# Transformer layer: sine/cosine-weighted linear attention followed by a three-layer feed-forward block

A Trainium2 kernel in raw Bass, and a series of changes to it. Each change is traced through the code, then its result is given.

The kernel works on 16 chunks of 512 rows, eight per batch entry, each as four sub-blocks of 128 rows. The first loop normalizes `x`, projects q, k and v, and sums the key-value products of a batch entry in PSUM. Later trips overlap the feed-forward block of chunk f, the attention of chunk f + 1 and, for the first batch entry, the projections of the second. SyncE moves data, TensorE multiplies into the banks `wp`, `acc`, `ffp` and `yp`, ScalarE and VectorE split operands into high and low parts and normalize, and GpSimd forms the sine half of q and adds the residuals through `x1n`, `x1` and `fo`. Each engine follows its own program, and counting semaphores alone order one engine against another.

## The inputs

The reference program's inputs, by name, type and shape:

~~~text
L0_attn_x: float32 [2, 4096, 256]
L0_attn_Wq: float32 [256, 256]
L0_attn_bq: float32 [256]
L0_attn_Wk: float32 [256, 256]
L0_attn_bk: float32 [256]
L0_attn_Wv: float32 [256, 256]
L0_attn_bv: float32 [256]
L0_attn_Wo: float32 [256, 256]
L0_attn_bo: float32 [256]
L0_ffn_k0: bool [512, 1024]
L0_ffn_k1: bool [1024, 1024]
L0_ffn_k2: bool [1024, 256]
L0_ffn_s0: float32 []
L0_ffn_s1: float32 []
L0_ffn_s2: float32 []
~~~

## The kernel

This version passes the check below. Parts that the changes do not touch are left out, as marked.

~~~python
from contextlib import ExitStack
import numpy as np
import concourse.bass as bass
from concourse import mybir
F32 = mybir.dt.float32
F32R = mybir.dt.float32r
F16 = mybir.dt.float16
U8 = mybir.dt.uint8
U32 = mybir.dt.uint32
ALU = mybir.AluOpType
ACT = mybir.ActivationFunctionType
P = 128
B, L, E = 2, 4096, 256
HEADS = 16
HD = E // HEADS
F = 1024
T = 4
CH = T * P
NB = L // CH
NCH = B * NB
KE = E // P
KF = F // P
G = 4
GW = E // G
VW = P + 1
EPS_DEN = 1e-4
EPS_LN = 1e-5
H1_SCALE = 2.0 ** -4
OUT_SCALE = 8.0 / H1_SCALE
def shape_tables():
    idx = (np.float32(np.pi / 2) * np.arange(1, L + 1, dtype=np.float32) / np.float32(L)).astype(np.float32)
    sc = np.stack([np.sin(idx), np.cos(idx)]).astype(np.float32)
    by = sc.reshape(2, NB, P, T)
    rows = np.ascontiguousarray(by.transpose(1, 0, 3, 2)).reshape(NB, 2 * CH)
    cols = np.ascontiguousarray(by.transpose(2, 1, 3, 0)).reshape(P, NB * T * 2)
    ident = np.eye(P, dtype=np.float32)
    r, c = np.arange(P)[:, None] % GW, np.arange(GW)[None, :]
    mask = (r // HD == c // HD).astype(np.float32)
    return rows, cols, ident, mask
def build(nc, x, wq_t, wkv_t, wo_t, bq, bkv, bo, k0, k1, k2, scales, rows_d, cols_d, ident_d, mask_d, out):
    ctx = ExitStack()
    with ctx:
        def sb(name, shape, dt=F32):
            return ctx.enter_context(nc.sbuf_tensor(name, shape, dt))
        def sem(name):
            return ctx.enter_context(nc.semaphore(name))
# ... lines 47 to 99 left out
        h2_lo = sb("h2_lo", [P, KF, CH], F16)
        fo = sb("fo", [P, T, E])
        wq_f = qsc[:, 0, :].rearrange("p (k e) -> p k e", k=KE)
        wo_f = qsc[:, 1, :].rearrange("p (k e) -> p k e", k=KE)
# ... lines 104 to 119 left out
                self.s_d = sem(name + "_d_done")
                self.s_d2 = sem(name + "_d2_done")
                self.s_mean = sem(name + "_mean_done")
                self.s_var = sem(name + "_var_done")
                self.s_std = sem(name + "_std_done")
                self.s_rstd = sem(name + "_rstd_done")
                self.s_nmr = sem(name + "_nmr_done")
        ln_a, ln_o, ln_2, ln_f = Norm("ln_a"), Norm("ln_o"), Norm("ln_2"), Norm("ln_f")
        def bank(name):
            return ctx.enter_context(nc.psum_tensor(name, [P, 512], F32))
        acc = [bank("acc0"), bank("acc1")]
        ffp = [bank("ffp0"), bank("ffp1")]
        yp = [bank("yp0"), bank("yp1")]
        wp = [bank("wp0"), bank("wp1")]
        s_first = sem("first_loads")
        s_late = sem("late_loads")
        s_xa = sem("xa_loaded")
        s_xr = sem("xr_loaded")
        s_rows = sem("pos_rows_loaded")
        s_free = sem("fo_free")
        s_whi = sem("w_hi_ready")
        s_wlo = sem("w_lo_ready")
        s_zero = sem("zero_ready")
        s_poshi = sem("pos_hi_ready")
        s_poslo = sem("pos_lo_ready")
        s_sc = sem("scale_terms")
        s_w0h = sem("w0_halves")
        s_ffw = sem("ffn_weights_ready")
        s_xn = sem("xn_ready")
        s_xtp = sem("xt_in_psum")
        s_xth = sem("xt_hi_ready")
        s_xtl = sem("xt_lo_ready")
        s_qp = sem("q_in_psum")
        s_q = sem("q_kept")
        s_kvp = sem("kv_in_psum")
        s_kv = sem("kv_biased")
        s_hi = sem("kv_hi_ready")
        s_lo = sem("kv_lo_ready")
        s_pc = sem("pos_in_v")
        s_acc = sem("acc_step_done")
        s_accz = sem("acc_closed")
        s_sum = sem("kv_sum_ready")
# ... lines 162 to 164 left out
        s_kvl = sem("kvt_lo_ready")
        s_qs = sem("q_sin_ready")
        s_qc = sem("q_cos_ready")
        s_qh = sem("qsc_hi_ready")
# ... lines 169 to 177 left out
        s_on = sem("o_normed")
        s_x1n = sem("x1n_ready")
        s_x1 = sem("x1_kept")
        s_xn2 = sem("xn2_ready")
# ... lines 182 to 185 left out
        s_hh = sem("h_hi_ready")
        s_hl = sem("h_lo_ready")
        s_yp = sem("y_in_psum")
        s_fc = sem("f_scale_ready")
        s_fo = sem("f_normed")
        s_out = sem("out_ready")
        x_c = x.rearrange("(c p t) e -> c p (t e)", p=P, t=T)
        out_c = out.rearrange("(c p t) e -> c p (t e)", p=P, t=T)
        def pick(ap, i):
            return ap[bass.ds(i, 1)].rearrange("o p f -> (o p) f")
        FIRST_LOADS, LATE_LOADS = 8, 9
        block = ctx.enter_context(nc.Block())
        @block.sync
        def _(sp):
            def load_x(a):
                src = pick(x_c, a)
                sp.wait_ge(s_xn, a * T)
                sp.dma_start(xa[:].rearrange("p t e -> p (t e)"), src).then_inc(s_xa, 16)
            def load_rows(c, pos):
                src = rows_d[bass.ds(pos, 1), :].to_broadcast([P, 2 * CH])
                sp.wait_ge(s_qs, c * G)
                sp.wait_ge(s_qc, c * G)
                sp.dma_start(pos_rows[:].rearrange("p s c -> p (s c)"), src).then_inc(s_rows, 16)
            def load_xr(c):
                src = pick(x_c, c)
                sp.wait_ge(s_x1, c)
                sp.wait_ge(s_xn2, c * T)
                sp.dma_start(x1n[:].rearrange("p t e -> p (t e)"), src).then_inc(s_xr, 16)
            def store(f):
                dst = pick(out_c, f)
                sp.wait_ge(s_out, f + 1)
                sp.dma_start(dst, fo[:].rearrange("p t e -> p (t e)")).then_inc(s_free, 16)
            sp.dma_start(xa[:].rearrange("p t e -> p (t e)"), x_c[0]).then_inc(s_xa, 16)
            sp.dma_start(ident[:], ident_d).then_inc(s_first, 16)
            sp.dma_start(wkv_f, wkv_t.rearrange("(k p) f -> p k f", p=P)).then_inc(s_first, 16)
            sp.dma_start(wq_f, wq_t.rearrange("(k p) f -> p k f", p=P)).then_inc(s_first, 16)
            sp.dma_start(wo_f, wo_t.rearrange("(k p) f -> p k f", p=P)).then_inc(s_first, 16)
            sp.dma_start(bq_col[:], bq.rearrange("(k p) -> p k", p=P), allow_slow_non_contiguous=True).then_inc(s_first, 16)
            sp.dma_start(bkv_row[:], bkv.to_broadcast([P, 2 * E])).then_inc(s_first, 16)
            sp.dma_start(bo_row[:], bo.to_broadcast([P, E])).then_inc(s_first, 16)
            sp.dma_start(pos_cols[:].rearrange("p c t s -> p (c t s)"), cols_d).then_inc(s_first, 16)
            sp.dma_start(mask[:], mask_d).then_inc(s_late, 16)
            for n in range(3):
                sp.dma_start(sv[:, n:n + 1], scales[n].to_broadcast([P, 1]),
                             allow_slow_non_contiguous=True).then_inc(s_late, 16)
            sp.dma_start(k0_u8.bitcast(U32), k0.rearrange("(k p) f -> p k f", p=P)).then_inc(s_late, 16)
            half = KF // 2
            sp.dma_start(k1_u8[:, 0:half].bitcast(U32), k1[0:half * P].rearrange("(k p) f -> p k f", p=P)).then_inc(s_late, 16)
            sp.dma_start(k1_u8[:, half:KF].bitcast(U32), k1[half * P:F].rearrange("(k p) f -> p k f", p=P)).then_inc(s_late, 16)
            sp.dma_start(k2_u8[:, 0:half].bitcast(U32), k2[0:half * P].rearrange("(k p) f -> p k f", p=P)).then_inc(s_late, 16)
            sp.dma_start(k2_u8[:, half:KF].bitcast(U32), k2[half * P:F].rearrange("(k p) f -> p k f", p=P)).then_inc(s_late, 16)
            load_rows(0, 0)
            load_xr(0)
            with sp.Fori(1, NB + 1) as a:
                load_x(a)
            with sp.Fori(0, NB - 1) as f:
                load_rows(f + 1, f + 1)
                load_xr(f + 1)
                load_x(f + (NB + 1))
                store(f)
            load_rows(NB, 0)
            load_xr(NB)
            store(NB - 1)
            with sp.Fori(NB, NCH - 1) as f:
                load_rows(f + 1, f - (NB - 1))
                load_xr(f + 1)
                store(f)
            store(NCH - 1)
            sp.wait_ge(s_free, 16 * (NCH + 1))
        @block.tensor
        def _(pe):
            def mm(dst, lhs, rhs, start, stop):
                return nc.tensor.matmul(dst, lhs, rhs, start=start, stop=stop)
            def passes(dst, pairs, acc_open=False):
                last = None
                n = 0
                for (lh, ll), (rh, rl) in pairs:
                    for u, v in ((lh, rh), (lh, rl), (ll, rh)):
                        last = mm(dst, u, v, n == 0 and not acc_open, n == 3 * len(pairs) - 1 and not acc_open)
                        n += 1
                return last
            def transpose_x(a):
                pe.wait_ge(s_xn, a * T + T)
                for h in range(KE):
                    for t in range(T):
                        last = nc.tensor.transpose(wp[h][:, t * P:(t + 1) * P], xn[:, t, h * P:(h + 1) * P], ident[:])
                    last.then_inc(s_xtp, 1)
            def project_q(a):
                pe.wait_ge(s_xtl, a * KE + KE)
                for h in range(KE):
                    m = slice(h * P, (h + 1) * P)
                    passes(wp[h][:], [((wq_hi[:, k, m], wq_lo[:, k, m]), (xt_hi[:, k, :], xt_lo[:, k, :]))
                                      for k in range(KE)]).then_inc(s_qp, 1)
            def project_kv(a, t):
                if t < 2:
                    pe.wait_ge(s_q, a * KE + t + 1)
                else:
                    pe.wait_ge(s_kv, a * T + t - 1)
                m = slice(t * P, (t + 1) * P)
                passes(wp[t % 2][:], [((xt_hi[:, k, m], xt_lo[:, k, m]), (wkv_hi[:, k, :], wkv_lo[:, k, :]))
                                      for k in range(KE)]).then_inc(s_kvp, 1)
            def sum_kv(a, t):
                pe.wait_ge(s_lo, (a * T + t + 1) * 3)
                pe.wait_ge(s_pc, (a * T + t + 1) * 2)
                b = t % 2
                for h in range(KE):
                    m = slice(h * P, (h + 1) * P)
                    last = passes(acc[h][:, 0:2 * VW], [((k_hi[:, b, m], k_lo[:, b, m]),
                                  (v_hi[:, b, h].rearrange("p s c -> p (s c)"),
                                   v_lo[:, b, h].rearrange("p s c -> p (s c)")))], acc_open=True)
                last.then_inc(s_acc, 1)
            def open_acc():
                for h in range(KE):
                    mm(acc[h][:, 0:2 * VW], zero_l[:], wkv_hi[:, 0, 0:2 * VW], True, False)
            def close_acc():
                for h in range(KE):
                    last = mm(acc[h][:, 0:2 * VW], zero_l[:], wkv_hi[:, 0, 0:2 * VW], False, True)
                last.then_inc(s_accz, 1)
            def attend(c, g):
                pe.wait_ge(s_ql, c * G + g + 1)
                if g >= 2:
                    pe.wait_ge(s_att, c * G + g - 1)
                passes(wp[g % 2][:], [((kvt_hi[:, g, :], kvt_lo[:, g, :]), (qsc_hi[:, g, :], qsc_lo[:, g, :]))]
                       ).then_inc(s_atp, 1)
            def project_o(c):
                pe.wait_ge(s_atl, c * KE + KE)
                for t in range(T):
                    m = slice(t * P, (t + 1) * P)
                    last = passes(wp[t // 2][:, (t % 2) * E:(t % 2 + 1) * E],
                                  [((att_hi[:, k, m], att_lo[:, k, m]), (wo_hi[:, k, :], wo_lo[:, k, :]))
                                   for k in range(KE)])
                    if t % 2:
                        last.then_inc(s_op, 1)
            def transpose_x2(c):
                pe.wait_ge(s_xn2, c * T + T)
                for h in range(KE):
                    for t in range(T):
                        last = nc.tensor.transpose(wp[h][:, t * P:(t + 1) * P], ob[:, t, h * P:(h + 1) * P], ident[:])
                    last.then_inc(s_x2p, 1)
            def hidden(f, n, w, hi, lo, kn):
                j = n % KF
                if n >= 2:
                    pe.wait_ge(s_hl, f * 2 * KF + n - 1)
                m = slice(j * P, (j + 1) * P)
                for k in range(kn):
                    mm(ffp[n % 2][:], w[:, k, m], hi[:, k, :], k == 0, False)
                    last = mm(ffp[n % 2][:], w[:, k, m], lo[:, k, :], False, k == kn - 1)
                last.then_inc(s_hp, 1)
            def layer0(f):
                pe.wait_ge(s_x2l, f * KE + KE)
                for j in range(KF):
                    hidden(f, j, w0, x2_hi, x2_lo, KE)
            def layer1(f, j):
                if j == 0:
                    pe.wait_ge(s_hl, f * 2 * KF + KF)
                hidden(f, KF + j, w1, h1_hi, h1_lo, KF)
            def layer2(f, t):
                if t == 0:
                    pe.wait_ge(s_hl, (f + 1) * 2 * KF)
                m = slice(t * P, (t + 1) * P)
                dst = yp[t // 2][:, (t % 2) * E:(t % 2 + 1) * E]
                for k in range(KF):
                    mm(dst, h2_hi[:, k, m], w2[:, k, :], k == 0, False)
                    last = mm(dst, h2_lo[:, k, m], w2[:, k, :], False, k == KF - 1)
                last.then_inc(s_yp, 1)
            pe.wait_ge(s_first, 16 * FIRST_LOADS)
            transpose_x(0)
            pe.wait_ge(s_wlo, 3)
            pe.wait_ge(s_zero, 1)
            open_acc()
            with pe.Fori(0, NB) as a:
                project_q(a)
                project_kv(a, 0)
                project_kv(a, 1)
                sum_kv(a, 0)
                project_kv(a, 2)
                sum_kv(a, 1)
                project_kv(a, 3)
                pe.wait_ge(s_kv, a * T + T)
# ... lines 365 to 412 left out
            f = NB - 1
            c, a = NB, NCH - 1
            layer0(f)
            project_q(a)
# ... lines 417 to 428 left out
            for j in range(3, KF):
                layer1(f, j)
                if j == 4:
                    pe.wait_ge(s_kvl, 2)
                    pe.wait_ge(s_kv, NCH * T)
                    attend(c, 0)
                    attend(c, 1)
# ... lines 436 to 442 left out
            transpose_x2(c)
            with pe.Fori(NB, NCH - 1) as f:
                c = f + 1
                layer0(f)
# ... lines 447 to 457 left out
                for t in range(T):
                    layer2(f, t)
            f = NCH - 1
            layer0(f)
            for j in range(KF):
                layer1(f, j)
            for t in range(T):
                layer2(f, t)
        @block.scalar
        def _(act):
            def std(ln, n, scale=1.0 / E):
                act.wait_ge(ln.s_var, n + 1)
                nc.scalar.activation(ln.std[:], ln.var[:], ACT.Sqrt, bias=eps_col[:], scale=scale
                                     ).then_inc(ln.s_std, 1)
            def split_x(a):
                for h in range(KE):
                    act.wait_ge(s_xtp, a * KE + h + 1)
                    nc.scalar.activation(xt_hi[:, h, :], wp[h][:], ACT.Copy).then_inc(s_xth, 1)
            def keep_q(a, pos):
                for h in range(KE):
                    act.wait_ge(s_qp, a * KE + h + 1)
                    nc.scalar.activation(q_all[:, h, bass.ds(pos * CH, CH)], wp[h][:], ACT.Relu,
                                         bias=bq_col[:, h:h + 1]).then_inc(s_q, 1)
            def split_kv(a, t, pos):
                b = t % 2
                act.wait_ge(s_kv, a * T + t + 1)
                if t >= 2:
                    act.wait_ge(s_acc, a * T + t - 1)
                nc.scalar.activation(k_hi[:, b, :], kv[:, b, 0:E], ACT.Relu).then_inc(s_hi, 1)
                v = kv[:, b, E:2 * E].rearrange("p (h c) -> p h c", h=KE)
                for s in range(2):
                    at = pos_cols[:, bass.ds(pos, 1), t, s:s + 1].rearrange("p o s -> p (o s)")
                    nc.scalar.activation(v_hi[:, b, :, s, 0:P], v, ACT.Copy, scale=at).then_inc(s_hi, 1)
            def split_q(c):
                for g in range(G):
                    act.wait_ge(s_qs, c * G + g + 1)
                    act.wait_ge(s_qc, c * G + g + 1)
                    if g == 0:
                        act.wait_ge(s_atp, c * G)
                    nc.scalar.activation(qsc_hi[:, g, :], qsc[:, g, :], ACT.Copy).then_inc(s_qh, 1)
            def split_att(c, k):
                act.wait_ge(s_att, c * G + 2 * k + 2)
                act.wait_ge(s_op, c * 2)
                nc.scalar.activation(att_hi[:, k, :], att[:, k, :], ACT.Copy).then_inc(s_ath, 1)
            def split_x2(c):
                for h in range(KE):
                    act.wait_ge(s_x2p, c * KE + h + 1)
                    nc.scalar.activation(x2_hi[:, h, :], wp[h][:], ACT.Copy).then_inc(s_x2h, 1)
            def hidden(f, n):
                act.wait_ge(s_hp, f * 2 * KF + n + 1)
                dst = (h1_hi if n < KF else h2_hi)[:, n % KF, :]
                nc.scalar.activation(dst, ffp[n % 2][:], ACT.Relu).then_inc(s_hh, 1)
            def layer0(f):
                for n in range(KF):
                    hidden(f, n)
            def keep_x1(f):
                act.wait_ge(s_x1n, f + 1)
                if isinstance(f, int) and f == NCH - 1:
                    act.wait_ge(s_out, f)
                nc.scalar.copy(x1[:], x1n[:]).then_inc(s_x1, 1)
            def norm_y(f):
                act.wait_ge(ln_f.s_nmr, f + 1)
                act.wait_ge(s_free, f * 16 + 16)
                for t in range(T):
                    nc.scalar.activation(fo[:, t, :], yp[t // 2][:, (t % 2) * E:(t % 2 + 1) * E], ACT.Identity,
                                         bias=ln_f.nmr[:, t:t + 1], scale=ln_f.std[:, t:t + 1]).then_inc(s_fo, 1)
            act.sem_inc(s_free, 16)
            act.wait_ge(s_zero, 2)
            act.wait_ge(s_first, 16 * FIRST_LOADS)
            std(ln_a, 0)
            nc.scalar.activation(wkv_hi[:], wkv_f, ACT.Copy).then_inc(s_whi, 1)
            nc.scalar.activation(wq_hi[:], wq_f, ACT.Copy).then_inc(s_whi, 1)
            split_x(0)
            nc.scalar.activation(wo_hi[:], wo_f, ACT.Copy).then_inc(s_whi, 1)
            with act.Fori(0, NB) as a:
                keep_q(a, a)
                split_kv(a, 0, a)
                split_kv(a, 1, a)
                std(ln_a, a + 1)
                split_kv(a, 2, a)
                split_kv(a, 3, a)
                split_x(a + 1)
            split_q(0)
            split_att(0, 0)
            split_att(0, 1)
            std(ln_o, 0)
            std(ln_2, 0)
            split_x2(0)
            with act.Fori(0, NB - 1) as f:
                c, a, pos = f + 1, f + NB, f
                layer0(f)
                split_q(c)
                keep_x1(f)
                hidden(f, 8)
                split_att(c, 0)
                hidden(f, 9)
                split_att(c, 1)
                hidden(f, 10)
                std(ln_o, c)
                keep_q(a, pos)
                hidden(f, 11)
                split_kv(a, 0, pos)
                hidden(f, 12)
                split_kv(a, 1, pos)
                std(ln_2, c)
                std(ln_a, a + 1)
                hidden(f, 13)
                split_kv(a, 2, pos)
                hidden(f, 14)
                split_kv(a, 3, pos)
                split_x2(c)
                hidden(f, 15)
                split_x(a + 1)
                std(ln_f, f, ocs[:, 2:3])
                norm_y(f)
            f = NB - 1
            c, a, pos = NB, NCH - 1, NB - 1
            layer0(f)
            keep_q(a, pos)
            split_kv(a, 0, pos)
            hidden(f, 8)
            split_kv(a, 1, pos)
            hidden(f, 9)
            split_kv(a, 2, pos)
            split_kv(a, 3, pos)
            hidden(f, 10)
            hidden(f, 11)
            split_q(c)
            keep_x1(f)
            hidden(f, 12)
            split_att(c, 0)
            hidden(f, 13)
            split_att(c, 1)
            hidden(f, 14)
            hidden(f, 15)
            std(ln_o, c)
            std(ln_2, c)
            std(ln_f, f, ocs[:, 2:3])
            norm_y(f)
            split_x2(c)
            with act.Fori(NB, NCH - 1) as f:
                c = f + 1
                layer0(f)
                split_q(c)
                keep_x1(f)
                hidden(f, 8)
                split_att(c, 0)
                hidden(f, 9)
                split_att(c, 1)
                hidden(f, 10)
                std(ln_o, c)
                hidden(f, 11)
                hidden(f, 12)
                std(ln_2, c)
                hidden(f, 13)
                hidden(f, 14)
                split_x2(c)
                hidden(f, 15)
                std(ln_f, f, ocs[:, 2:3])
                norm_y(f)
            f = NCH - 1
            keep_x1(f)
            for n in range(2 * KF):
                hidden(f, n)
# ... lines 622 to 624 left out
        def _(dve):
            def low(dst, src, hi, sign_op=None, scalar=0.0):
                return nc.vector.scalar_tensor_tensor(out=dst, in0=src, scalar=scalar, in1=hi,
                                                      op0=sign_op, op1=ALU.subtract)
            def stats(ln, n, tiles, free=None):
                for t in range(T):
                    if free is not None:
                        free(t)
                    nc.vector.bn_stats(ln.stats[:, t, :], tiles[t]).then_inc(ln.s_stats, 1)
                dve.wait_ge(ln.s_stats, n * T + T)
                even, odd = ln.stats[:, :, 1], ln.stats[:, :, 4]
                nc.vector.tensor_tensor(ln.d[:, 1, :], even, odd, ALU.subtract).then_inc(ln.s_d, 1)
                nc.vector.tensor_tensor(ln.d[:, 0, :], even, odd, ALU.add).then_inc(ln.s_d, 1)
                nc.vector.tensor_tensor(ln.d[:, 2, :], ln.stats[:, :, 2], ln.stats[:, :, 5], ALU.add
                                        ).then_inc(ln.s_d, 1)
                dve.wait_ge(ln.s_d, n * 3 + 3)
                nc.vector.tensor_tensor(ln.d[:, 3, :], ln.d[:, 1, :], ln.d[:, 1, :], ALU.mult).then_inc(ln.s_d2, 1)
                nc.vector.tensor_scalar(ln.mean[:], ln.d[:, 0, :], 0.5, None, ALU.mult).then_inc(ln.s_mean, 1)
                dve.wait_ge(ln.s_d2, n + 1)
                nc.vector.scalar_tensor_tensor(out=ln.var[:], in0=ln.d[:, 3, :], scalar=E / 4.0, in1=ln.d[:, 2, :],
                                               op0=ALU.mult, op1=ALU.add).then_inc(ln.s_var, 1)
            def rstd(ln, n):
                dve.wait_ge(ln.s_std, n + 1)
                nc.vector.reciprocal(ln.rstd[:], ln.std[:]).then_inc(ln.s_rstd, 1)
                dve.wait_ge(ln.s_rstd, n + 1)
                dve.wait_ge(ln.s_mean, n + 1)
            def norm_tiles(ln, dst, src, done):
                for t in range(T):
                    nc.vector.tensor_scalar(dst[:, t, :], src[:, t, :], ln.mean[:, t:t + 1], ln.rstd[:, t:t + 1],
                                            ALU.subtract, ALU.mult).then_inc(done, 1)
            def norm_x_stats(a):
                dve.wait_ge(s_xa, a * 16 + 16)
                stats(ln_a, a, [xa[:, t, :] for t in range(T)])
            def norm_x(a):
                rstd(ln_a, a)
                dve.wait_ge(s_xtp, a * KE)
                norm_tiles(ln_a, xn, xa, s_xn)
            def split_x(a):
                for h in range(KE):
                    dve.wait_ge(s_xth, a * KE + h + 1)
                    nc.vector.tensor_tensor(xt_lo[:, h, :], wp[h][:], xt_hi[:, h, :].bitcast(F32), ALU.subtract
                                            ).then_inc(s_xtl, 1)
            def bias_kv(a, t):
                b = t % 2
                dve.wait_ge(s_kvp, a * T + t + 1)
                nc.vector.tensor_tensor(kv[:, b, :], wp[b][:], bkv_row[:], ALU.add).then_inc(s_kv, 1)
            def split_kv(a, t, pos):
                b = t % 2
                dve.wait_ge(s_hi, (a * T + t + 1) * 3)
                low(k_lo[:, b, :], kv[:, b, 0:E], k_hi[:, b, :].bitcast(F32), ALU.max).then_inc(s_lo, 1)
                v = kv[:, b, E:2 * E].rearrange("p (h c) -> p h c", h=KE)
                for s in range(2):
                    at = pos_cols[:, bass.ds(pos, 1), t, s:s + 1].rearrange("p o s -> p (o s)")
                    low(v_lo[:, b, :, s, 0:P], v, v_hi[:, b, :, s, 0:P].bitcast(F32), ALU.mult, at
                        ).then_inc(s_lo, 1)
            def head_matrices(b):
# ... lines 681 to 685 left out
                for g in range(G):
# ... lines 687 to 690 left out
                    for s in range(2):
                        o0 = r0 if s == 0 else GW - r0
                        dst = slice(o0, o0 + GW)
                        nc.vector.tensor_tensor(kvt[dst, g, num], kv_sum[src, h, s, r0:r0 + GW], mask[src, :],
                                                ALU.mult).then_inc(s_kvt, 1)
                        nc.vector.tensor_scalar(kvt[dst, g, dn], mask[src, :], kv_sum[src, h, s, P:P + 1], None,
                                                ALU.mult).then_inc(s_kvt, 1)
                dve.wait_ge(s_kvt, (b + 1) * 4 * G)
# ... lines 699 to 702 left out
            def q_cos(c, pos):
                dve.wait_ge(s_rows, c * 16 + 16)
                dve.wait_ge(s_ql, c * G)
                for g in range(G):
                    r0 = (g % 2) * GW
                    nc.vector.tensor_tensor(qsc[GW - r0:2 * GW - r0, g, :],
                                            q_all[r0:r0 + GW, g // 2, bass.ds(pos * CH, CH)],
                                            pos_rows[r0:r0 + GW, 1, :], ALU.mult).then_inc(s_qc, 1)
            def split_q(c):
                for g in range(G):
                    dve.wait_ge(s_qh, c * G + g + 1)
                    nc.vector.tensor_tensor(qsc_lo[:, g, :], qsc[:, g, :], qsc_hi[:, g, :].bitcast(F32),
                                            ALU.subtract).then_inc(s_ql, 1)
            def divide(c, k):
                for g in (2 * k, 2 * k + 1):
                    r0 = (g % 2) * GW
                    dve.wait_ge(s_atp, c * G + g + 1)
                    nc.vector.tensor_scalar(att[r0:r0 + GW, k, :], wp[g % 2][GW - r0:2 * GW - r0, :], EPS_DEN, None,
                                            ALU.max).then_inc(s_den, 1)
                dve.wait_ge(s_den, c * G + 2 * k + 2)
# ... lines 723 to 728 left out
            def split_att(c, k):
                dve.wait_ge(s_ath, c * KE + k + 1)
                nc.vector.tensor_tensor(att_lo[:, k, :], att[:, k, :], att_hi[:, k, :].bitcast(F32),
                                        ALU.subtract).then_inc(s_atl, 1)
            def bias_o(c):
                dve.wait_ge(s_x2p, c * KE)
                for i in range(2):
                    dve.wait_ge(s_op, c * 2 + i + 1)
                    nc.vector.tensor_tensor(ob[:, 2 * i:2 * i + 2, :], wp[i][:].rearrange("p (t e) -> p t e", t=2),
                                            bo_row[:].rearrange("p (o e) -> p o e", o=1).to_broadcast([P, 2, E]), ALU.add).then_inc(s_ob, 1)
                dve.wait_ge(s_ob, c * 2 + 2)
                stats(ln_o, c, [ob[:, t, :] for t in range(T)])
            def norm_o(c):
                rstd(ln_o, c)
                norm_tiles(ln_o, ob, ob, s_on)
            def stats_x1(c):
                dve.wait_ge(s_x1n, c + 1)
                stats(ln_2, c, [x1n[:, t, :] for t in range(T)])
            def norm_x1(c):
                rstd(ln_2, c)
                norm_tiles(ln_2, ob, x1n, s_xn2)
            def split_x2(c):
                for h in range(KE):
                    dve.wait_ge(s_x2h, c * KE + h + 1)
                    nc.vector.tensor_tensor(x2_lo[:, h, :], wp[h][:], x2_hi[:, h, :], ALU.subtract
                                            ).then_inc(s_x2l, 1)
            def hidden(f, n):
                dve.wait_ge(s_hh, f * 2 * KF + n + 1)
                hi, lo = (h1_hi, h1_lo) if n < KF else (h2_hi, h2_lo)
                low(lo[:, n % KF, :], ffp[n % 2][:], hi[:, n % KF, :], ALU.max).then_inc(s_hl, 1)
            def layer0(f):
                for n in range(KF):
                    hidden(f, n)
            def stats_y(f):
                stats(ln_f, f, [yp[t // 2][:, (t % 2) * E:(t % 2 + 1) * E] for t in range(T)],
                      lambda t: dve.wait_ge(s_yp, f * T + (t | 1) + 1))
            def norm_y(f):
                rstd(ln_f, f)
                nc.vector.tensor_scalar(ln_f.std[:], ln_f.rstd[:], ocs[:, 1:2], None, ALU.mult).then_inc(s_fc, 1)
                dve.wait_ge(s_fc, f + 1)
                nc.vector.scalar_tensor_tensor(out=ln_f.nmr[:], in0=ln_f.mean[:], scalar=-1.0, in1=ln_f.std[:],
                                               op0=ALU.mult, op1=ALU.mult).then_inc(ln_f.s_nmr, 1)
            nc.vector.memset(zero_l[:].bitcast(U32), 0).then_inc(s_zero, 1)
            nc.vector.memset(eps_col[:], EPS_LN).then_inc(s_zero, 1)
            norm_x_stats(0)
            norm_x(0)
            dve.wait_ge(s_first, 16 * FIRST_LOADS)
            nc.vector.tensor_copy(pos_hi[:], pos_cols[:]).then_inc(s_poshi, 1)
            dve.wait_ge(s_poshi, 1)
            nc.vector.tensor_tensor(pos_lo[:], pos_cols[:], pos_hi[:].bitcast(F32), ALU.subtract).then_inc(s_poslo, 1)
            for n, (lo, full, hi) in enumerate(((wkv_lo, wkv_f, wkv_hi), (wq_lo, wq_f, wq_hi))):
                dve.wait_ge(s_whi, n + 1)
                nc.vector.tensor_tensor(lo[:], full, hi[:].bitcast(F32), ALU.subtract).then_inc(s_wlo, 1)
            split_x(0)
            dve.wait_ge(s_whi, 3)
# ... lines 784 to 786 left out
            dve.wait_ge(s_sc, 1)
            nc.vector.tensor_scalar(sgn[:], sgn[:], -1.0, None, ALU.add).then_inc(s_sc, 1)
            dve.wait_ge(s_sc, 2)
            nc.vector.tensor_tensor(sab[:], sv[:], sgn[:], ALU.mult).then_inc(s_sc, 1)
            nc.vector.tensor_scalar(ksc[:, 0:1], sgn[:, 1:2], 2.0 * H1_SCALE, None, ALU.mult).then_inc(s_sc, 1)
            nc.vector.tensor_scalar(ksc[:, 1:2], sgn[:, 1:2], -H1_SCALE, None, ALU.mult).then_inc(s_sc, 1)
            dve.wait_ge(s_sc, 5)
            nc.vector.tensor_tensor(ocs[:, 0:1], sab[:, 0:1], sab[:, 1:2], ALU.mult).then_inc(s_sc, 1)
# ... lines 795 to 860 left out
            f = NB - 1
            c, a, pos = NB, NCH - 1, NB - 1
            layer0(f)
            bias_kv(a, 0)
# ... lines 865 to 892 left out
            split_x2(c)
            with dve.Fori(NB, NCH - 1) as f:
                c = f + 1
                q_cos(c, f - (NB - 1))
# ... lines 897 to 916 left out
                norm_y(f)
            f = NCH - 1
            for n in range(2 * KF):
                hidden(f, n)
            stats_y(f)
            norm_y(f)
        @block.gpsimd
        def _(pool):
            def pos_in_v(a, pos):
                for t in range(T):
                    b = t % 2
                    if t < 2:
                        pool.wait_ge(s_acc, a * T)
                    else:
                        pool.wait_ge(s_acc, a * T + t - 1)
                    here = (slice(None), bass.ds(pos, 1), t, slice(None))
                    whole = pos_cols[here].to_broadcast([P, KE, 2])
                    for v, other in ((v_hi, pos_lo), (v_lo, pos_hi)):
                        part = other[:].bitcast(F32)[here].to_broadcast([P, KE, 2])
                        nc.gpsimd.tensor_tensor(v[:, b, :, :, P], whole, part, ALU.subtract).then_inc(s_pc, 1)
            def q_sin(c, pos, steps_of_a):
                if steps_of_a is not None:
                    pool.wait_ge(s_pc, steps_of_a * 2 * T)
                pool.wait_ge(s_rows, c * 16 + 16)
                pool.wait_ge(s_q, c * KE + KE)
                pool.wait_ge(s_ql, c * G)
                for g in range(G):
                    r0 = (g % 2) * GW
                    if g > 0:
                        pool.wait_ge(s_qs, c * G + g)
                    nc.gpsimd.tensor_tensor(qsc[r0:r0 + GW, g, :], q_all[r0:r0 + GW, g // 2, bass.ds(pos * CH, CH)],
                                            pos_rows[r0:r0 + GW, 0, :], ALU.mult).then_inc(s_qs, 1)
            def add_x(c):
                pool.wait_ge(s_xr, c * 16 + 16)
                pool.wait_ge(s_qs, c * G + G)
                pool.wait_ge(s_on, c * T + T)
                nc.gpsimd.tensor_tensor(x1n[:], ob[:], x1n[:], ALU.add).then_inc(s_x1n, 1)
            def add_x1(f):
                pool.wait_ge(s_fo, f * T + T)
                pool.wait_ge(s_x1, f + 1)
                nc.gpsimd.tensor_tensor(fo[:], fo[:], x1[:], ALU.add).then_inc(s_out, 1)
                pool.wait_ge(s_out, f + 1)
            pool.wait_ge(s_poslo, 1)
            pos_in_v(0, 0)
            pool.wait_ge(s_sc, 5)
            nc.gpsimd.tensor_scalar(w0_half, k0_u8, sgn[:, 0:1], 0.0, ALU.mult, ALU.add).then_inc(s_w0h, 1)
            pool.wait_ge(s_w0h, 1)
            nc.gpsimd.tensor_tensor(w0[:], w0_half[:, 0:KE], w0_half[:, KE:2 * KE], ALU.subtract).then_inc(s_ffw, 1)
            nc.gpsimd.tensor_scalar(w1[:], k1_u8, ksc[:, 0:1], ksc[:, 1:2], ALU.mult, ALU.add).then_inc(s_ffw, 1)
            nc.gpsimd.tensor_scalar(w2[:], k2_u8, 2.0, -1.0, ALU.mult, ALU.add).then_inc(s_ffw, 1)
            with pool.Fori(1, NB) as a:
                pos_in_v(a, a)
            pool.wait_ge(s_wlo, 3)
            q_sin(0, 0, NB)
            add_x(0)
            with pool.Fori(0, NB - 1) as f:
                q_sin(f + 1, f + 1, f + NB)
                add_x(f + 1)
                pos_in_v(f + NB, f)
                add_x1(f)
            f = NB - 1
            pos_in_v(NCH - 1, NB - 1)
            q_sin(NB, 0, NCH)
            add_x(NB)
            add_x1(f)
            with pool.Fori(NB, NCH - 1) as f:
                q_sin(f + 1, f - (NB - 1), None)
                add_x(f + 1)
                add_x1(f)
            add_x1(NCH - 1)
def kernel(L0_attn_x, L0_attn_Wq, L0_attn_bq, L0_attn_Wk, L0_attn_bk, L0_attn_Wv, L0_attn_bv, L0_attn_Wo,
           L0_attn_bo, L0_ffn_k0, L0_ffn_k1, L0_ffn_k2, L0_ffn_s0, L0_ffn_s1, L0_ffn_s2):
    import concourse.bacc as bacc
    from concourse.bass_utils import run_bass_kernel_spmd
    def a(v):
        return np.asarray(v)
    def rows(*v):
        return np.ascontiguousarray(np.concatenate([a(u).reshape(1, -1) for u in v], axis=1))
    pos_rows, pos_cols, ident, mask = shape_tables()
    arrays = {
        "x": np.ascontiguousarray(a(L0_attn_x).reshape(B * L, E)),
        "wq_t": np.ascontiguousarray(a(L0_attn_Wq).T),
        "wkv_t": np.ascontiguousarray(np.concatenate([a(L0_attn_Wk).T, a(L0_attn_Wv).T], axis=1)),
        "wo_t": np.ascontiguousarray(a(L0_attn_Wo).T),
        "bq": a(L0_attn_bq),
        "bkv": rows(L0_attn_bk, L0_attn_bv),
# ... lines 1003 to 1012 left out
    d = {n: nc.dram_tensor(n, list(v.shape), mybir.dt.from_np(v.dtype), kind="ExternalInput").ap()
         for n, v in arrays.items()}
    out = nc.dram_tensor("out", [B * L, E], F32, kind="ExternalOutput").ap()
# ... lines 1016 to 1020 left out
~~~

## The check

Each version is built for the chip and then run in the instruction-level simulator with its race detector on. The run must end, and the outputs must be finite and agree with the reference within bounds. A version can fail by a data race (a PSUM bank conflict among them), a semaphore race, a deadlock, NaN or inf, wrong values, a read of memory that it has not written, or a refusal by the build. The simulator fills memory that was never written with NaN and refuses most reads of bytes that still belong to an earlier tile.

## Change 1, to the kernel above

~~~diff
--- before.py
+++ after.py
@@ -136,7 +136,7 @@
         s_xa = sem("xa_loaded")
         s_xr = sem("xr_loaded")
         s_rows = sem("pos_rows_loaded")
-        s_free = sem("fo_free")
+        s_stored = sem("out_stored")
         s_whi = sem("w_hi_ready")
         s_wlo = sem("w_lo_ready")
         s_zero = sem("zero_ready")
@@ -214,7 +214,7 @@
             def store(f):
                 dst = pick(out_c, f)
                 sp.wait_ge(s_out, f + 1)
-                sp.dma_start(dst, fo[:].rearrange("p t e -> p (t e)")).then_inc(s_free, 16)
+                sp.dma_start(dst, fo[:].rearrange("p t e -> p (t e)")).then_inc(s_stored, 16)
             sp.dma_start(xa[:].rearrange("p t e -> p (t e)"), x_c[0]).then_inc(s_xa, 16)
             sp.dma_start(ident[:], ident_d).then_inc(s_first, 16)
             sp.dma_start(wkv_f, wkv_t.rearrange("(k p) f -> p k f", p=P)).then_inc(s_first, 16)
@@ -251,7 +251,7 @@
                 load_xr(f + 1)
                 store(f)
             store(NCH - 1)
-            sp.wait_ge(s_free, 16 * (NCH + 1))
+            sp.wait_ge(s_stored, 16 * NCH)
         @block.tensor
         def _(pe):
             def mm(dst, lhs, rhs, start, stop):
@@ -324,7 +324,9 @@
                     last.then_inc(s_x2p, 1)
             def hidden(f, n, w, hi, lo, kn):
                 j = n % KF
-                if n >= 2:
+                if n < 2:
+                    pe.wait_ge(s_hl, f * 2 * KF)
+                else:
                     pe.wait_ge(s_hl, f * 2 * KF + n - 1)
                 m = slice(j * P, (j + 1) * P)
                 for k in range(kn):
@@ -342,6 +344,7 @@
             def layer2(f, t):
                 if t == 0:
                     pe.wait_ge(s_hl, (f + 1) * 2 * KF)
+                    pe.wait_ge(s_fo, f * T)
                 m = slice(t * P, (t + 1) * P)
                 dst = yp[t // 2][:, (t % 2) * E:(t % 2 + 1) * E]
                 for k in range(KF):
@@ -481,7 +484,9 @@
             def split_kv(a, t, pos):
                 b = t % 2
                 act.wait_ge(s_kv, a * T + t + 1)
-                if t >= 2:
+                if t < 2:
+                    act.wait_ge(s_acc, a * T)
+                else:
                     act.wait_ge(s_acc, a * T + t - 1)
                 nc.scalar.activation(k_hi[:, b, :], kv[:, b, 0:E], ACT.Relu).then_inc(s_hi, 1)
                 v = kv[:, b, E:2 * E].rearrange("p (h c) -> p h c", h=KE)
@@ -512,16 +517,14 @@
                     hidden(f, n)
             def keep_x1(f):
                 act.wait_ge(s_x1n, f + 1)
-                if isinstance(f, int) and f == NCH - 1:
-                    act.wait_ge(s_out, f)
+                act.wait_ge(s_out, f)
                 nc.scalar.copy(x1[:], x1n[:]).then_inc(s_x1, 1)
             def norm_y(f):
                 act.wait_ge(ln_f.s_nmr, f + 1)
-                act.wait_ge(s_free, f * 16 + 16)
+                act.wait_ge(s_stored, f * 16)
                 for t in range(T):
                     nc.scalar.activation(fo[:, t, :], yp[t // 2][:, (t % 2) * E:(t % 2 + 1) * E], ACT.Identity,
                                          bias=ln_f.nmr[:, t:t + 1], scale=ln_f.std[:, t:t + 1]).then_inc(s_fo, 1)
-            act.sem_inc(s_free, 16)
             act.wait_ge(s_zero, 2)
             act.wait_ge(s_first, 16 * FIRST_LOADS)
             std(ln_a, 0)
@@ -545,9 +548,9 @@
             split_x2(0)
             with act.Fori(0, NB - 1) as f:
                 c, a, pos = f + 1, f + NB, f
+                keep_x1(f)
                 layer0(f)
                 split_q(c)
-                keep_x1(f)
                 hidden(f, 8)
                 split_att(c, 0)
                 hidden(f, 9)
@@ -572,6 +575,7 @@
                 norm_y(f)
             f = NB - 1
             c, a, pos = NB, NCH - 1, NB - 1
+            keep_x1(f)
             layer0(f)
             keep_q(a, pos)
             split_kv(a, 0, pos)
@@ -583,7 +587,6 @@
             hidden(f, 10)
             hidden(f, 11)
             split_q(c)
-            keep_x1(f)
             hidden(f, 12)
             split_att(c, 0)
             hidden(f, 13)
@@ -597,9 +600,9 @@
             split_x2(c)
             with act.Fori(NB, NCH - 1) as f:
                 c = f + 1
+                keep_x1(f)
                 layer0(f)
                 split_q(c)
-                keep_x1(f)
                 hidden(f, 8)
                 split_att(c, 0)
                 hidden(f, 9)
@@ -761,7 +764,7 @@
                     hidden(f, n)
             def stats_y(f):
                 stats(ln_f, f, [yp[t // 2][:, (t % 2) * E:(t % 2 + 1) * E] for t in range(T)],
-                      lambda t: dve.wait_ge(s_yp, f * T + (t | 1) + 1))
+                      lambda t: dve.wait_ge(s_yp, f * T + t + 1))
             def norm_y(f):
                 rstd(ln_f, f)
                 nc.vector.tensor_scalar(ln_f.std[:], ln_f.rstd[:], ocs[:, 1:2], None, ALU.mult).then_inc(s_fc, 1)
@@ -937,6 +940,9 @@
             def q_sin(c, pos, steps_of_a):
                 if steps_of_a is not None:
                     pool.wait_ge(s_pc, steps_of_a * 2 * T)
+                if not isinstance(c, int) or c > 0:
+                    pool.wait_ge(s_x1n, c)
+                    pool.wait_ge(s_out, c - 1)
                 pool.wait_ge(s_rows, c * 16 + 16)
                 pool.wait_ge(s_q, c * KE + KE)
                 pool.wait_ge(s_ql, c * G)
@@ -955,7 +961,6 @@
                 pool.wait_ge(s_fo, f * T + T)
                 pool.wait_ge(s_x1, f + 1)
                 nc.gpsimd.tensor_tensor(fo[:], fo[:], x1[:], ALU.add).then_inc(s_out, 1)
-                pool.wait_ge(s_out, f + 1)
             pool.wait_ge(s_poslo, 1)
             pos_in_v(0, 0)
             pool.wait_ge(s_sc, 5)
~~~

The change replaces s_free with s_stored, moves keep_x1 ahead of layer0, revises several reuse waits, and makes stats_y wait for each yp tile singly. Two things are to be checked: whether keep_x1 overwrites x1 only after add_x1 has read the previous chunk, and whether bn_stats never reads a yp bank while layer2 writes it.

`x1` is written by the copy in `keep_x1` on ScalarE and read by `add_x1` on GpSimd. Every `keep_x1(f)` now passes `act.wait_ge(s_out, f)`. Each `add_x1` raises `s_out` by one on completion, in the order of f, so a count of f means that `add_x1(f - 1)` has finished reading. The first place holds.

`layer2(f, t)` writes 256 columns of `yp[t // 2]`, so t = 0 and t = 1 are the two halves of `yp0`, 512 fp32 columns and one 2 KiB bank. `s_yp` rises with the last matmul of each t. The waits in `layer2` stand under `if t == 0:`, so nothing in `layer2` holds back the sixteen matmuls of t = 1.

The new wait lets `bn_stats` of t = 0 start at `s_yp` of 4f + 1, when only the first half is done. TensorE may then still be writing columns 256 to 511 of that bank. The Trainium skill, on the page PSUM — Partial Sum Buffer, says that two engines on one bank and quadrant collide even on disjoint columns. VectorE's read of `yp0` races with the matmuls of `layer2(f, 1)`.

Verdict: it fails with a data race.

Result: the version failed with a data race.

~~~text
PsumBankConflict: PSUM bank conflict (core 0): DVE READ(yp0) and the earlier PE WRITE(yp0) both use PSUM bank 4, partitions 0-31, and nothing orders them: the earlier instruction is PE instruction #906 and engine DVE is only synchronized with PE instructions through #890. Two engines may not access one 2048-byte PSUM bank within the same 32-partition quadrant at the same time, reads included and whether or not their bytes overlap (here partitions 0-127 on PE and 0-127 on DVE): the bank is one single-ported RAM per partition and the hardware does not arbitrate. On trn2 the NEFF runs to completion and NRT reports TRAINIUM_NC_ERROR_TYPE_PSUM_COLLISION (NRT_EXEC_COMPLETED_WITH_ERR, code 1004), a colliding read can return corrupted data and a colliding Activation or DVE write is mostly dropped; measured for every pairing of a PE write, an Activation read or write and a DVE read or write in one block, clean across quadrants and across banks. Order the two with a semaphore wait, or put them on different banks. (neuron-cc's scheduler fences such pairs, in a pass concourse does not run; Tile serializes the accesses to each PSUM bank.)
[cut]
~~~

## Change 2, to the kernel above

~~~diff
--- before.py
+++ after.py
@@ -136,7 +136,7 @@
         s_xa = sem("xa_loaded")
         s_xr = sem("xr_loaded")
         s_rows = sem("pos_rows_loaded")
-        s_free = sem("fo_free")
+        s_stored = sem("out_stored")
         s_whi = sem("w_hi_ready")
         s_wlo = sem("w_lo_ready")
         s_zero = sem("zero_ready")
@@ -214,7 +214,7 @@
             def store(f):
                 dst = pick(out_c, f)
                 sp.wait_ge(s_out, f + 1)
-                sp.dma_start(dst, fo[:].rearrange("p t e -> p (t e)")).then_inc(s_free, 16)
+                sp.dma_start(dst, fo[:].rearrange("p t e -> p (t e)")).then_inc(s_stored, 16)
             sp.dma_start(xa[:].rearrange("p t e -> p (t e)"), x_c[0]).then_inc(s_xa, 16)
             sp.dma_start(ident[:], ident_d).then_inc(s_first, 16)
             sp.dma_start(wkv_f, wkv_t.rearrange("(k p) f -> p k f", p=P)).then_inc(s_first, 16)
@@ -251,7 +251,7 @@
                 load_xr(f + 1)
                 store(f)
             store(NCH - 1)
-            sp.wait_ge(s_free, 16 * (NCH + 1))
+            sp.wait_ge(s_stored, 16 * NCH)
         @block.tensor
         def _(pe):
             def mm(dst, lhs, rhs, start, stop):
@@ -324,7 +324,9 @@
                     last.then_inc(s_x2p, 1)
             def hidden(f, n, w, hi, lo, kn):
                 j = n % KF
-                if n >= 2:
+                if n < 2:
+                    pe.wait_ge(s_hl, f * 2 * KF)
+                else:
                     pe.wait_ge(s_hl, f * 2 * KF + n - 1)
                 m = slice(j * P, (j + 1) * P)
                 for k in range(kn):
@@ -342,6 +344,7 @@
             def layer2(f, t):
                 if t == 0:
                     pe.wait_ge(s_hl, (f + 1) * 2 * KF)
+                    pe.wait_ge(s_fo, f * T)
                 m = slice(t * P, (t + 1) * P)
                 dst = yp[t // 2][:, (t % 2) * E:(t % 2 + 1) * E]
                 for k in range(KF):
@@ -481,7 +484,9 @@
             def split_kv(a, t, pos):
                 b = t % 2
                 act.wait_ge(s_kv, a * T + t + 1)
-                if t >= 2:
+                if t < 2:
+                    act.wait_ge(s_acc, a * T)
+                else:
                     act.wait_ge(s_acc, a * T + t - 1)
                 nc.scalar.activation(k_hi[:, b, :], kv[:, b, 0:E], ACT.Relu).then_inc(s_hi, 1)
                 v = kv[:, b, E:2 * E].rearrange("p (h c) -> p h c", h=KE)
@@ -512,16 +517,14 @@
                     hidden(f, n)
             def keep_x1(f):
                 act.wait_ge(s_x1n, f + 1)
-                if isinstance(f, int) and f == NCH - 1:
-                    act.wait_ge(s_out, f)
+                act.wait_ge(s_out, f)
                 nc.scalar.copy(x1[:], x1n[:]).then_inc(s_x1, 1)
             def norm_y(f):
                 act.wait_ge(ln_f.s_nmr, f + 1)
-                act.wait_ge(s_free, f * 16 + 16)
+                act.wait_ge(s_stored, f * 16)
                 for t in range(T):
                     nc.scalar.activation(fo[:, t, :], yp[t // 2][:, (t % 2) * E:(t % 2 + 1) * E], ACT.Identity,
                                          bias=ln_f.nmr[:, t:t + 1], scale=ln_f.std[:, t:t + 1]).then_inc(s_fo, 1)
-            act.sem_inc(s_free, 16)
             act.wait_ge(s_zero, 2)
             act.wait_ge(s_first, 16 * FIRST_LOADS)
             std(ln_a, 0)
@@ -545,9 +548,9 @@
             split_x2(0)
             with act.Fori(0, NB - 1) as f:
                 c, a, pos = f + 1, f + NB, f
+                keep_x1(f)
                 layer0(f)
                 split_q(c)
-                keep_x1(f)
                 hidden(f, 8)
                 split_att(c, 0)
                 hidden(f, 9)
@@ -572,6 +575,7 @@
                 norm_y(f)
             f = NB - 1
             c, a, pos = NB, NCH - 1, NB - 1
+            keep_x1(f)
             layer0(f)
             keep_q(a, pos)
             split_kv(a, 0, pos)
@@ -937,6 +941,8 @@
             def q_sin(c, pos, steps_of_a):
                 if steps_of_a is not None:
                     pool.wait_ge(s_pc, steps_of_a * 2 * T)
+                if not isinstance(c, int) or c > 1:
+                    pool.wait_ge(s_out, c - 1)
                 pool.wait_ge(s_rows, c * 16 + 16)
                 pool.wait_ge(s_q, c * KE + KE)
                 pool.wait_ge(s_ql, c * G)
@@ -955,7 +961,6 @@
                 pool.wait_ge(s_fo, f * T + T)
                 pool.wait_ge(s_x1, f + 1)
                 nc.gpsimd.tensor_tensor(fo[:], fo[:], x1[:], ALU.add).then_inc(s_out, 1)
-                pool.wait_ge(s_out, f + 1)
             pool.wait_ge(s_poslo, 1)
             pos_in_v(0, 0)
             pool.wait_ge(s_sc, 5)
~~~

The change replaces s_free with s_stored, revises several reuse waits, places keep_x1 before layer0 in the first loop and at f = NB - 1, and moves add_x1's closing wait into q_sin. Two things are to be checked: whether x1 is overwritten only after add_x1 reads it, and whether s_x1 counts one copy per chunk, made before load_xr refills x1n.

`keep_x1(f)` now waits for `s_out` to reach f wherever it stands, and `add_x1` raises `s_out` once per chunk. A copy into `x1` therefore starts only after `add_x1(f - 1)` has read the buffer. The first place holds.

The loop over f = 0 to 6 calls `keep_x1` once per trip, which leaves `s_x1` at 7. At f = 7 the added call stands before `layer0(f)`, and the earlier one after `split_q(c)` is still there, so chunk 7 is copied twice: `s_x1` becomes 8 and then 9.

`load_xr(8)` waits for `s_x1` of 8 and `s_xn2` of 32. The first copy supplies the 8, and `split_x2(7)`, earlier on ScalarE, already depended on the 32. The DMA may thus refill `x1n` with chunk 8 straight after the first copy. The second copy waits only for `s_x1n` of 8 and `s_out` of 7, both already reached, and nothing makes it wait for `s_xr` of 144, the count after this DMA. It reads `x1n` unordered against that DMA. The surplus count also releases `load_xr(9)` too soon, but a chunk later.

Verdict: it fails with a data race.

Result: the version failed with a data race.

~~~text
RaceCondition: Single-core race (core 0)
READ(x1n) without proper synchronization with prior op WRITE(x1n) that updates xr_loaded to 144, but this READ only waited on xr_loaded >= 128. The prior op is SDMA packets on HWDGE queue of SP (qSPDynamicHW) engines 0,1,2,3,4,5,6,7,8,9,10,11,12,13,14,15 (#57 on engine 0).
Prior Instruction I-137 :  SP DMACopy wait:S[xn2_ready]>=32 out=[dt.float32@x1n_set:[[1024, 128], [1, 1024]]] in=[dt.float32@x_set+1048576:[[1024, 128], [1, 1024]]] queue=qSPDynamicHW mode=Copy oob_is_err=True cce_op=AluOpType.bypass single_packet=False ant_dge_precooked=True  update:S[xr_loaded]+=16
Current Instruction I-2319 : ACT TensorCopy wait:S[out_ready]>=7 out=[dt.float32@x1_set:[[1024, 128], [1, 1024]]] in=[dt.float32@x1n_set:[[1024, 128], [1, 1024]]]  update:S[x1_kept]++1
  Fil
~~~

## Change 3, to the kernel above

~~~diff
--- before.py
+++ after.py
@@ -948,14 +948,12 @@
                                             pos_rows[r0:r0 + GW, 0, :], ALU.mult).then_inc(s_qs, 1)
             def add_x(c):
                 pool.wait_ge(s_xr, c * 16 + 16)
-                pool.wait_ge(s_qs, c * G + G)
                 pool.wait_ge(s_on, c * T + T)
                 nc.gpsimd.tensor_tensor(x1n[:], ob[:], x1n[:], ALU.add).then_inc(s_x1n, 1)
             def add_x1(f):
                 pool.wait_ge(s_fo, f * T + T)
                 pool.wait_ge(s_x1, f + 1)
                 nc.gpsimd.tensor_tensor(fo[:], fo[:], x1[:], ALU.add).then_inc(s_out, 1)
-                pool.wait_ge(s_out, f + 1)
             pool.wait_ge(s_poslo, 1)
             pos_in_v(0, 0)
             pool.wait_ge(s_sc, 5)
~~~

The change removes the wait on s_qs from add_x and the closing wait on s_out from add_x1. Two things are to be checked: whether add_x touches no bytes that need q_sin to have finished, and whether every keep_x1 that overwrites x1 is still ordered after the add_x1 that reads the previous chunk.

`add_x(c)` touches `ob` and `x1n`; `q_sin(c)` touches `q_all`, `pos_rows` and `qsc`, so they share no bytes. The order between them on the Pool cores also survives, through `s_on` of 4c + 4. `norm_o(c)` needs the statistics of `bias_o(c)`, which waits for `s_op`; `project_o(c)` waits for `s_atl`, the split of `att`; `divide` takes `att` from `wp` after `s_atp` of 4c + g + 1; `attend` waits for `s_ql`, VectorE's `split_q` for `s_qh`, and ScalarE's `split_q` for `s_qs` of 4c + g + 1. At g = 3 that is 4c + 4, the count that the removed line asked for.

For f up to 14, `keep_x1(f)` follows `split_q(f + 1)` on ScalarE, which waits for `q_sin(f + 1)`. That call waits for `s_rows` of 16(f + 1) + 16, which only the DMA of `load_rows(f + 1)` can supply. SyncE issues this DMA after `store(f - 1)`, whose wait is `s_out` of f. So `add_x1(f - 1)` has completed before `x1` is overwritten, and before `q_sin(f + 1)` issues a multiply behind it on Pool. At f = 15 the explicit `act.wait_ge(s_out, f)` does the same.

Verdict: it passes the check.

Result: the version passed the check.

## Change 4, to the kernel above

~~~diff
--- before.py
+++ after.py
@@ -937,6 +937,8 @@
             def q_sin(c, pos, steps_of_a):
                 if steps_of_a is not None:
                     pool.wait_ge(s_pc, steps_of_a * 2 * T)
+                if not isinstance(c, int) or c > 1:
+                    pool.wait_ge(s_out, c - 1)
                 pool.wait_ge(s_rows, c * 16 + 16)
                 pool.wait_ge(s_q, c * KE + KE)
                 pool.wait_ge(s_ql, c * G)
@@ -955,7 +957,6 @@
                 pool.wait_ge(s_fo, f * T + T)
                 pool.wait_ge(s_x1, f + 1)
                 nc.gpsimd.tensor_tensor(fo[:], fo[:], x1[:], ALU.add).then_inc(s_out, 1)
-                pool.wait_ge(s_out, f + 1)
             pool.wait_ge(s_poslo, 1)
             pos_in_v(0, 0)
             pool.wait_ge(s_sc, 5)
~~~

The change removes the closing wait on s_out from add_x1 and has q_sin wait for s_out to reach c - 1 when c is a loop value or exceeds 1. Two things are to be checked: whether each such threshold is met by add_x1 calls earlier in the pool's order, and whether keep_x1 overwrites x1 only after add_x1 has read it.

Each `add_x1` raises `s_out` by one. `q_sin(0, 0, NB)` has c = 0 and skips the new wait. In the loop over f = 0 to 6, `q_sin(f + 1, ...)` asks for f, and `add_x1(0)` to `add_x1(f - 1)` stand before it on the Pool queue, f increments. `q_sin(NB, 0, NCH)` asks for 7, and the loop has issued seven. In the loop over f = 8 to 14 the call asks for f, and `add_x1(7)` before that loop makes the first threshold of 8 reachable. No threshold counts an `add_x1` that comes later, so the Pool queue cannot block itself.

`keep_x1(f)` for f up to 14 stands after `split_q(f + 1)` on ScalarE. `split_q(f + 1)` waits for `s_qs` above 4(f + 1), which `q_sin(f + 1)` supplies, and that call issues its multiplies only after `s_out` has reached f. So `add_x1(f - 1)` has read `x1` before the copy starts. For f = 15 there is no `q_sin(16)`, and `keep_x1` itself carries `act.wait_ge(s_out, f)`. Every overwrite of `x1` stays ordered.

Verdict: it passes the check.

Result: the version passed the check.

## Change 5, to the kernel above

~~~diff
--- before.py
+++ after.py
@@ -136,7 +136,7 @@
         s_xa = sem("xa_loaded")
         s_xr = sem("xr_loaded")
         s_rows = sem("pos_rows_loaded")
-        s_free = sem("fo_free")
+        s_stored = sem("out_stored")
         s_whi = sem("w_hi_ready")
         s_wlo = sem("w_lo_ready")
         s_zero = sem("zero_ready")
@@ -214,7 +214,7 @@
             def store(f):
                 dst = pick(out_c, f)
                 sp.wait_ge(s_out, f + 1)
-                sp.dma_start(dst, fo[:].rearrange("p t e -> p (t e)")).then_inc(s_free, 16)
+                sp.dma_start(dst, fo[:].rearrange("p t e -> p (t e)")).then_inc(s_stored, 16)
             sp.dma_start(xa[:].rearrange("p t e -> p (t e)"), x_c[0]).then_inc(s_xa, 16)
             sp.dma_start(ident[:], ident_d).then_inc(s_first, 16)
             sp.dma_start(wkv_f, wkv_t.rearrange("(k p) f -> p k f", p=P)).then_inc(s_first, 16)
@@ -251,7 +251,7 @@
                 load_xr(f + 1)
                 store(f)
             store(NCH - 1)
-            sp.wait_ge(s_free, 16 * (NCH + 1))
+            sp.wait_ge(s_stored, 16 * NCH)
         @block.tensor
         def _(pe):
             def mm(dst, lhs, rhs, start, stop):
@@ -512,16 +512,14 @@
                     hidden(f, n)
             def keep_x1(f):
                 act.wait_ge(s_x1n, f + 1)
-                if isinstance(f, int) and f == NCH - 1:
-                    act.wait_ge(s_out, f)
+                act.wait_ge(s_out, f)
                 nc.scalar.copy(x1[:], x1n[:]).then_inc(s_x1, 1)
             def norm_y(f):
                 act.wait_ge(ln_f.s_nmr, f + 1)
-                act.wait_ge(s_free, f * 16 + 16)
+                act.wait_ge(s_stored, f * 16)
                 for t in range(T):
                     nc.scalar.activation(fo[:, t, :], yp[t // 2][:, (t % 2) * E:(t % 2 + 1) * E], ACT.Identity,
                                          bias=ln_f.nmr[:, t:t + 1], scale=ln_f.std[:, t:t + 1]).then_inc(s_fo, 1)
-            act.sem_inc(s_free, 16)
             act.wait_ge(s_zero, 2)
             act.wait_ge(s_first, 16 * FIRST_LOADS)
             std(ln_a, 0)
@@ -545,9 +543,9 @@
             split_x2(0)
             with act.Fori(0, NB - 1) as f:
                 c, a, pos = f + 1, f + NB, f
+                keep_x1(f)
                 layer0(f)
                 split_q(c)
-                keep_x1(f)
                 hidden(f, 8)
                 split_att(c, 0)
                 hidden(f, 9)
~~~

The change replaces s_free and its initial increment with s_stored, makes keep_x1 always wait on s_out, and moves keep_x1 ahead of layer0 in the first loop. Two things are to be checked: whether norm_y's threshold of f * 16 covers every earlier store of fo, and whether the earlier keep_x1 waits only on work that can finish before layer0(f).

Each `store` adds 16 to `s_stored`, and `norm_y(f)` asks for 16f, which is the f stores 0 to f - 1 in full. `store(f)` waits for `s_out` of f + 1, so it cannot start before `norm_y(f)` and `add_x1(f)`, and only one store is in flight. The old pair, 16 in advance and a threshold of 16f + 16, counted the same stores; the closing 16 * NCH counts all sixteen.

In the first loop `keep_x1(f)` asks for `s_x1n` of f + 1. ScalarE's earlier `split_x2(f)` already depended on it, through `transpose_x2(f)`, `s_xn2` and `stats_x1(f)`. It also asks for `s_out` of f, from `add_x1(f - 1)`. That add needs `norm_y(f - 1)` and `keep_x1(f - 1)`, both earlier on ScalarE. Ahead of it on the Pool queue stand `q_sin(f)`, which `split_q(f)` has waited for, `add_x(f)`, and `pos_in_v(f + 7, f - 1)`, whose largest `s_acc` threshold, 4(f + 7) + 2, ScalarE's `split_kv` at t = 3 has already passed. Nothing needed comes from `layer0(f)`. Later calls up to f = 14 stay behind `split_q(f + 1)`.

Verdict: it passes the check.

Result: the version passed the check.

## Change 6, on top of change 5

~~~diff
--- before.py
+++ after.py
@@ -324,7 +324,9 @@
                     last.then_inc(s_x2p, 1)
             def hidden(f, n, w, hi, lo, kn):
                 j = n % KF
-                if n >= 2:
+                if n < 2:
+                    pe.wait_ge(s_hl, f * 2 * KF)
+                else:
                     pe.wait_ge(s_hl, f * 2 * KF + n - 1)
                 m = slice(j * P, (j + 1) * P)
                 for k in range(kn):
@@ -342,6 +344,7 @@
             def layer2(f, t):
                 if t == 0:
                     pe.wait_ge(s_hl, (f + 1) * 2 * KF)
+                    pe.wait_ge(s_fo, f * T)
                 m = slice(t * P, (t + 1) * P)
                 dst = yp[t // 2][:, (t % 2) * E:(t % 2 + 1) * E]
                 for k in range(KF):
@@ -481,7 +484,9 @@
             def split_kv(a, t, pos):
                 b = t % 2
                 act.wait_ge(s_kv, a * T + t + 1)
-                if t >= 2:
+                if t < 2:
+                    act.wait_ge(s_acc, a * T)
+                else:
                     act.wait_ge(s_acc, a * T + t - 1)
                 nc.scalar.activation(k_hi[:, b, :], kv[:, b, 0:E], ACT.Relu).then_inc(s_hi, 1)
                 v = kv[:, b, E:2 * E].rearrange("p (h c) -> p h c", h=KE)
@@ -570,6 +575,7 @@
                 norm_y(f)
             f = NB - 1
             c, a, pos = NB, NCH - 1, NB - 1
+            keep_x1(f)
             layer0(f)
             keep_q(a, pos)
             split_kv(a, 0, pos)
@@ -581,7 +587,6 @@
             hidden(f, 10)
             hidden(f, 11)
             split_q(c)
-            keep_x1(f)
             hidden(f, 12)
             split_att(c, 0)
             hidden(f, 13)
@@ -595,9 +600,9 @@
             split_x2(c)
             with act.Fori(NB, NCH - 1) as f:
                 c = f + 1
+                keep_x1(f)
                 layer0(f)
                 split_q(c)
-                keep_x1(f)
                 hidden(f, 8)
                 split_att(c, 0)
                 hidden(f, 9)
@@ -935,6 +940,9 @@
             def q_sin(c, pos, steps_of_a):
                 if steps_of_a is not None:
                     pool.wait_ge(s_pc, steps_of_a * 2 * T)
+                if not isinstance(c, int) or c > 0:
+                    pool.wait_ge(s_x1n, c)
+                    pool.wait_ge(s_out, c - 1)
                 pool.wait_ge(s_rows, c * 16 + 16)
                 pool.wait_ge(s_q, c * KE + KE)
                 pool.wait_ge(s_ql, c * G)
@@ -953,7 +961,6 @@
                 pool.wait_ge(s_fo, f * T + T)
                 pool.wait_ge(s_x1, f + 1)
                 nc.gpsimd.tensor_tensor(fo[:], fo[:], x1[:], ALU.add).then_inc(s_out, 1)
-                pool.wait_ge(s_out, f + 1)
             pool.wait_ge(s_poslo, 1)
             pos_in_v(0, 0)
             pool.wait_ge(s_sc, 5)
~~~

The change adds reuse waits to the tensor engine's hidden, layer2 and the scalar split_kv, moves the later keep_x1 calls before layer0, and shifts add_x1's closing wait into q_sin with one on s_x1n. Two things are to be checked: whether the engines' new waits form no cycle, and whether each chunk reaches x1 once, after add_x1 read the previous one.

`hidden` has n below 2 only in `layer0(f)`; its 16f on `s_hl` is the count that `layer2(f - 1, 0)` also asks for. `layer2(f, 0)` adds `s_fo` of 4f, the copies of `norm_y(f - 1)`, which ScalarE issues before its own `layer0(f)`. `split_kv(a, t)` for t below 2 asks `s_acc` for 4a, the sums of chunk a - 1, whose `split_kv` calls are earlier on ScalarE. `q_sin(c)` asks for `s_x1n` of c and `s_out` of c - 1, supplied by `add_x(c - 1)` and `add_x1(c - 2)`, both earlier on Pool. `keep_x1(f)` needs `add_x(f)`, on which the earlier `split_x2(f)` depended, and `add_x1(f - 1)`, fed by the earlier `norm_y(f - 1)`. Every wait points back, so no cycle closes.

`keep_x1` is called seven times in the first loop, once at f = 7, seven times in the last loop and once at f = 15: sixteen copies for sixteen chunks. Each waits for `s_out` of f, so `add_x1(f - 1)` has read `x1`, and `s_x1` of c releases `load_xr(c)` only after the copy of chunk c - 1.

Verdict: it passes the check.

Result: the version passed the check.
